# A change to a kernel

A Trainium2 kernel in raw Bass. Each change is traced through the code before it is run; then its result is given, and at the end why.

## The inputs

The reference program's inputs, by name, type and shape:

~~~text
x: float32 [32, 128, 256]
ctx_1024: float32 [32, 128, 256]
mask_BxS2_ik0: int32 [32, 128]
g_xattn: float32 [2]
g_ffn: float32 [2]
L0_xattn_W_Q: float32 [256, 256]
L0_xattn_b_Q: float32 [256]
L0_xattn_W_K: float32 [256, 256]
L0_xattn_b_K: float32 [256]
L0_xattn_W_V: float32 [256, 256]
L0_xattn_b_V: float32 [256]
L0_xattn_W_O: float32 [256, 256]
L0_xattn_b_O: float32 [256]
L0_ffn_router_w: float32 [256, 8]
L0_ffn_router_b: float32 [8]
L0_ffn_W1: float32 [8, 256, 1024]
L0_ffn_b1: float32 [8, 1024]
L0_ffn_W2: float32 [8, 1024, 256]
L0_ffn_b2: float32 [8, 256]
L1_xattn_Wq: float32 [256, 256]
L1_xattn_Wk: float32 [256, 256]
L1_xattn_Wv: float32 [256, 256]
L1_ffn_router_w: float32 [8, 256]
L1_ffn_w_gate: float32 [8, 512, 256]
L1_ffn_w_up: float32 [8, 512, 256]
L1_ffn_w_down: float32 [8, 256, 512]
~~~

## The kernel

This version passes the check below. Parts that the changes do not touch are left out, as marked.

~~~python
from contextlib import ExitStack
import numpy as np
import concourse.bass as bass
from concourse import mybir
F32 = mybir.dt.float32
F32R = mybir.dt.float32r
I32 = mybir.dt.int32
U32 = mybir.dt.uint32
ACT = mybir.ActivationFunctionType
ALU = mybir.AluOpType
AX = mybir.AxisListType
B, S, D, NH, DK = 32, 128, 256, 16, 16
T = B * S
E = 8
F0, F1 = 1024, 512
G = 4
NG = B // G
TS = 256
REG = T + TS
NT = (2 * T - E) // TS + E
ROW = D + 2
W0N = 2 * F0 + 8 * D + 8
W1N = 2 * 2 * F1 + 4 * D
EPS = 1e-5
JIT = 0.02
MAGIC = 0x5F3759DF
NEG_L, NEG_R = 320000.0, 3125.0
NPB, NPT = 3, 3
SHIFT = ((0, 0, 0, 0), (0, 0, 0, 0))
C_ID, C_UT, C_ONE, C_CAUS = 0, 128, 256, 384
C_IOTA = 512
C_REG = C_IOTA + 32
C_LT = C_REG + 32
C_TILE = C_LT + 64
C_TOK = C_TILE + NT - E
C_PAD = C_TOK + 2 * B
NC_ = C_PAD + ROW
def constants():
# ... lines 39 to 44 left out
    c[:, C_IOTA:C_IOTA + 32] = np.tile(np.arange(E), G)
    c[:, C_REG:C_REG + 32] = np.tile(np.arange(E) * REG, G)
# ... lines 47 to 55 left out
    def __init__(self, sem=None, val=None):
        self.sem, self.val, self.used = sem, val, False
class Queue:
    def __init__(self, sem):
        self.sem, self.ops = sem, []
    def __call__(self, fn, *waits):
        tok = Tok(self.sem)
        self.add(fn, waits, tok)
        return tok
    def dma(self, fn, done, *waits):
        tok = done.next()
        self.add(fn, waits, tok)
        return tok
    def add(self, fn, waits, tok):
        flat = []
        for w in waits:
            flat += [x for x in w if x is not None] if isinstance(w, (list, tuple)) else ([] if w is None else [w])
        for w in flat:
            w.used = True
        self.ops.append((fn, flat, tok))
    def number(self):
        n = 0
        for _, _, tok in self.ops:
            if tok.sem is self.sem and tok.used:
                n += 1
                tok.val = n
# ... lines 82 to 98 left out
    def __init__(self, sem):
        self.sem, self.n = sem, 0
    def next(self):
        self.n += 16
        return Tok(self.sem, self.n)
class Ring:
    def __init__(self, bufs):
        self.bufs, self.last, self.i = bufs, [[] for _ in bufs], -1
    def take(self):
        self.i = (self.i + 1) % len(self.bufs)
        was = self.last[self.i]
        self.last[self.i] = []
        return self.bufs[self.i], was, self.last[self.i]
def program(nc, A):
    ctx = ExitStack()
    with ctx:
        def sb(name, shape, dt=F32):
            return ctx.enter_context(nc.sbuf_tensor(name, shape, dt))
        def sem(name):
            return ctx.enter_context(nc.semaphore(name))
        def done(name):
            return Done(sem(name))
        xs_d = nc.dram_tensor("xs_scr", (E * REG, ROW), F32, kind="Internal").ap()
        ys_d = nc.dram_tensor("ys_scr", (2 * T, D), F32, kind="Internal").ap()
        xs1_d = nc.dram_tensor("xs1_scr", (E * REG, ROW), F32, kind="Internal").ap()
        ys1_d = nc.dram_tensor("ys1_scr", (2 * T, D), F32, kind="Internal").ap()
        cst = sb("cst", [128, NC_])
        X = sb("X", [128, B, D])
        KXR = sb("KXR", [128, 2 * 4096], F32R)
        PTR = sb("PTR", [128, 4096], F32R)
        VA = sb("VA", [128, 3, 2, NH, 17])
        WR = sb("WR", [128, 4, 2, 2, D], F32R)
        QR = sb("QR", [128, 2, 2, 2, 512], F32R)
# ... lines 132 to 134 left out
        XR = sb("XR", [128, 2, G, ROW])
        OT = sb("OT", [128, 2, 2, 2, 128], F32R)
        U4 = sb("U4", [128, 4 * ROW + 4 * D])
        MK = sb("MK", [128, 2, G, 128], F32R)
        IR = sb("IR", [128, 128], F32R)
# ... lines 140 to 142 left out
        bo = sb("bo", [128, D])
        gt = sb("gt", [128, 4])
        th = sb("th", [128, 4])
        xi = sb("xi", [128, 2, 2], I32)
        xg = sb("xg", [128, 2, 2])
        st6 = sb("st6", [128, 2, G, 6])
        mv = sb("mv", [128, 2, G, 2])
        rs = sb("rs", [128, 2, 4, G])
        rsi = sb("rsi", [128, 2, 2, G], I32)
        mx = sb("mx", [128, 4, 4])
        rec = sb("rec", [128, 2, NH])
        LG = sb("LG", [128, G, E])
        m8 = sb("m8", [128, G, 8])
        i8 = sb("i8", [128, G, 8], U32)
        i8f = sb("i8f", [128, 2, G])
        MM = sb("MM", [128, 2, G, E])
        SEL = sb("SEL", [128, G, E])
        rt = sb("rt", [128, 8, G, E])
        PX = sb("PX", [128, G, E])
        PM = sb("PM", [128, 2, G, E])
        PF = sb("PF", [128, 2, G])
        PI = sb("PI", [128, 2, 2, G], I32)
        GA = sb("GA", [128, 2, 2, B])
        CR = sb("CR", [128, B + 1, E])
# ... lines 167 to 173 left out
        KX = KXR[:, :].rearrange("p (r z m h k) -> p r z m h k", r=2, z=2, m=2, h=8)
        KXF = KXR[:, :].bitcast(F32).rearrange("p (r n) -> p r n", r=2)
        XS = QR[:, 0, :, 0, :]
        WH = KXR[:, 0:4096]
        WL = KXR[:, 4096:8192]
        HH = PTR[:, 0:2048].rearrange("p (f n) -> p f n", f=8)
        HL = PTR[:, 2048:4096].rearrange("p (f n) -> p f n", f=8)
        XT = PTR[:, 0:2048].rearrange("p (z t n) -> p z t n", z=2, t=2)
        CT = PTR[:, 2048:4096].rearrange("p (z t n) -> p z t n", z=2, t=2)
        b2s = XR[:, :, :, :].rearrange("p k g d -> p (k g d)")[:, 3 * 2 * D:4 * 2 * D].rearrange("p (r d) -> p r d", r=2)
        WS = XR[:, :, :, :].rearrange("p k g d -> p (k g d)")[:, 0:4 * 2 * D].rearrange("p (w t n) -> p w t n", w=4, t=2)
        KT = U1[:, 0:4096].bitcast(F32R).rearrange("p (r b z m k) -> p r b z m k", r=2, b=G, z=2, m=2)
        LT = U2[:, 0:1024].rearrange("p (t n) -> p t n", t=2)
        XN = U2[:, 1024:2048].rearrange("p (g d) -> p g d", g=G)
        XR2 = U2[:, 2040:4104].rearrange("p (k g d) -> p k g d", k=2, g=G)
        CX = U2[:, 2048:4096].rearrange("p (r t n) -> p r t n", r=2, t=2)
        PB = U3[:, 0:NPB * 512].rearrange("p (r h k) -> p r h k", r=NPB, h=4)
        PT = U3[:, NPB * 512:(NPB + NPT) * 512].rearrange("p (r h k) -> p r h k", r=NPT, h=4)
        MI = U3[:, 3072:3584].bitcast(I32).rearrange("p (g k) -> p g k", g=G)
        MF = U3[:, 3584:4096].rearrange("p (g k) -> p g k", g=G)
        HB = U3[:, 0:4096].rearrange("p (r f n) -> p r f n", r=2, f=8)
        YF = [u[:, i * 2048:(i + 1) * 2048].rearrange("p (k g d) -> p k g d", k=2, g=G) for u in (U1, U2, U3) for i in range(2)]
        YL = U4[:, 0:8 * D].rearrange("p (r k d) -> p r k d", r=4, k=2)
        ON = U4[:, 4 * D:6 * D].rearrange("p (r d) -> p r d", r=2)
        xt = U4[:, 0:4 * ROW].rearrange("p (r a d) -> p r a d", r=2, a=2)
        yo = U4[:, 4 * ROW:4 * ROW + 4 * D].rearrange("p (r a d) -> p r a d", r=2, a=2)
        PS = [ctx.enter_context(nc.psum_tensor(f"ps{i}", [128, 512], F32)) for i in range(8)]
# ... lines 201 to 220 left out
        def load(dst, src, d=d_w):
            tw.append(sp.dma(lambda e: e.dma_start(dst, src), d))
        xin = A["x"].rearrange("b s d -> s b d")
        t_x = {}
        def load_x(g):
            t_x[g] = sp.dma(lambda e: e.dma_start(X[:, g * G:(g + 1) * G, :], xin[:, g * G:(g + 1) * G, :]), d_x)
# ... lines 227 to 244 left out
        o_ring = Ring([PS[5]])
        def mm(out, lhsT, rhs, first, last):
            return lambda e: e.matmul(out, lhsT, rhs, start=first, stop=last)
        def halves(dst_h, dst_l, src, waits, waits_dst):
            th_ = act(lambda e: e.activation(dst_h, src, ACT.Copy), waits, waits_dst)
            return low(dst_h, dst_l, src, th_)
        def low(dst_h, dst_l, src, t_high, q=dve):
            return q(lambda e: e.tensor_tensor(dst_l, src, dst_h.bitcast(F32), ALU.subtract), t_high)
        def product(o, left, right, first, last, *waits):
            (wh, wl), (xh, xl) = left, right
            pe(mm(o, wh, xh, first, False), *waits)
            pe(mm(o, wh, xl, False, False))
            return pe(mm(o, wl, xh, False, last))
        last = {}
        def users(key):
            return last.setdefault(key, [])
        def fresh(key):
            was = last.get(key, [])
            last[key] = []
            return was
        def rsqrt_start(r, js, t_stats):
            v = rs[:, r, 0, js]
            t0 = dve(lambda e: e.tensor_scalar(v, mv[:, r, js, 1], EPS, None, ALU.add), t_stats, fresh(("rs", r, js.start)))
            t1 = dve(lambda e: e.tensor_scalar(rsi[:, r, 0, js], v.bitcast(I32), 1, None, ALU.arith_shift_right), t0)
            return dve(lambda e: e.tensor_scalar(rsi[:, r, 1, js], rsi[:, r, 0, js], -1.0, float(MAGIC), ALU.mult, ALU.add), t1)
        def rsqrt_steps(r, js, tc, n, q):
            v, y, a, b = (rs[:, r, i, js] for i in range(4))
            for k in n:
                cur = y if k else rsi[:, r, 1, js].bitcast(F32)
                ta = q(lambda e, c=cur: e.tensor_tensor(a, c, c, ALU.mult), tc)
                tb = q(lambda e: e.tensor_tensor(b, a, v, ALU.mult), ta)
                tb = q(lambda e: e.tensor_scalar(b, b, -0.5, 1.5, ALU.mult, ALU.add), tb)
                tc = q(lambda e, c=cur: e.tensor_tensor(y, c, b, ALU.mult), tb)
            return tc
        def attention_phase(L, t_ysc, also):
# ... lines 280 to 286 left out
            t_scat = []
            t_wq = dve(lambda e: e.tensor_scalar(WS[:, 0], WS[:, 0], -0.25, None, ALU.mult), t_wl[L])
            t_ws = []
            for i in range((4, 3)[L]):
# ... lines 291 to 293 left out
            def out_bias():
                if L == 1:
                    return
                bank, was, now = misc.take()
                tb = dve(lambda e: e.tensor_copy(ON[:, 0].rearrange("p (t n) -> p t n", t=2), bqk[:, 2, :, None].to_broadcast([128, 2, 128])), t_load)
                for t in range(2):
                    tp = pe(mm(bank[:, 0:D], ON[:, 0, t * 128:(t + 1) * 128], WS[:, 3, t], t == 0, t == 1), tb, was, t_load)
                users("xr").append(tp)
                users(("on", 0)).append(tp)
                t1 = dve(lambda e: e.tensor_tensor(bo[:, :], bo[:, :], bank[:, 0:D], ALU.add), tp)
                now.append(t1)
                t_bo.append(dve(lambda e: e.tensor_scalar(bo[:, :], bo[:, :], th[:, 0:1], None, ALU.mult), t1, t_th))
            put_off = []
            def load_y(b):
                r = b % 2
                stage[("yl", b)] = sp.dma(lambda e: e.dma_start(
                    YL[:, r], ys_d.rearrange("(k b p) d -> p b k d", k=2, p=128)[:, b]), d_yl[r],
                    t_ysc, fresh(("yl", r)))
            def add_y(b):
                r = b % 2
                t1 = (pool if b >= G else dve)(lambda e: e.tensor_tensor(YL[:, r, 0], YL[:, r, 0], YL[:, r, 1], ALU.add), stage[("yl", b)])
                t2 = dve(lambda e: e.tensor_tensor(X[:, b], X[:, b], YL[:, r, 0], ALU.add), t1)
                users(("yl", r)).append(t2)
                t_xup[("in", b)] = t2
            def load_ctx(g):
                r = g % 2
                stage[("ctx", g)] = sp.dma(lambda e: e.dma_start(
                    CX[:, r], A["ctx_t"].rearrange("(t p) n -> p t n", p=128)[:, :, g * 512:(g + 1) * 512]), d_ctx[r], fresh(("cx", r)))
                if L == 1:
                    stage[("mi", g)] = sp.dma(lambda e: e.dma_start(
                        MI[:, :, :], A["mask_BxS2_ik0"][g * G:(g + 1) * G, :].rearrange("b s -> (b s)").partition_broadcast(128)
                        .rearrange("p (b s) -> p b s", b=G)), d_mi, fresh("mi"))
            def stats1(b):
                g, j = b // G, b % G
                t1 = dve(lambda e: e.bn_stats(st6[:, 0, j], X[:, b]), t_x[g] if L == 0 else t_xup[("in", b)], fresh(("st", 0, j)))
                stage[("st1", b)] = dve(lambda e: e.bn_aggr(mv[:, 0, j], st6[:, 0, j]), t1, fresh(("mv", 0, j)))
            def scale1(g):
                stage[("rs1", g)] = rsqrt_start(0, slice(0, G), [stage[("st1", g * G + j)] for j in range(G)])
            def steps1(g, n):
                stage[("rs1", g)] = rsqrt_steps(0, slice(0, G), stage[("rs1", g)], n, pool if g else dve)
            def norm1(g):
                tl_ = []
                wx = fresh("xn")
                for j in range(G):
                    b = g * G + j
                    tl_.append(dve(lambda e, b=b, j=j: e.tensor_scalar(XN[:, j], X[:, b], mv[:, 0, j, 0:1], rs[:, 0, 1, j:j + 1], ALU.subtract, ALU.mult),
                                   stage[("rs1", g)], wx))
                    users(("mv", 0, j)).append(tl_[-1])
                users(("rs", 0, 0)).extend(tl_)
                t_ln1[g] = tl_
            def mask(g):
                if L == 0:
                    return
                r = g % 2
                ta = pool(lambda e: e.tensor_scalar(MF, MI, -NEG_R, NEG_R, ALU.mult, ALU.add), stage[("mi", g)], fresh("mf"))
                users("mi").append(ta)
                ca = cst[:, None, C_CAUS:C_CAUS + 128].to_broadcast([128, G, 128])
                stage[("mk", g)] = dve(lambda e: e.tensor_tensor(MK[:, r], MF, ca, ALU.add), ta, fresh(("mk", r)))
                users("mf").append(stage[("mk", g)])
            def transposed(src, t, waits_src):
                bank, was, now = misc.take()
                for j in range(G):
                    tp = pe(lambda e, j=j: e.transpose(bank[:, j * 128:(j + 1) * 128], src[:, j, t * 128:(t + 1) * 128], ident),
                            waits_src, was, t_load)
                return bank, tp, now
            def prep_t(g, t):
                bank, tp, now = transposed(XN[:, :, :], t, t_ln1[g])
                ta = act(lambda e: e.activation(XT[:, 0, t], bank[:, :], ACT.Copy), tp, fresh("xt"))
                users("xn").append(tp)
                def rest():
                    tl_ = low(XT[:, 0, t], XT[:, 1, t], bank[:, :], ta)
                    now.append(tl_)
                    stage.setdefault(("xt", g), []).append(tl_)
                put_off.append(rest)
            def prep_ct(g):
                r = g % 2
                ta = act(lambda e: e.activation(CT[:, 0], CX[:, r], ACT.Copy), stage[("ctx", g)], fresh("ct"))
                stage[("ct", g)] = low(CT[:, 0], CT[:, 1], CX[:, r], ta, pool if g else dve)
                users(("cx", r)).append(stage[("ct", g)])
            def proj(dh, dl, w, src, m, t_src, waits_dst, bias, into):
# ... lines 374 to 379 left out
                if L == 0:
                    ta = act(lambda e: e.activation(dh, o, ACT.Identity, bias=bias[:, m:m + 1]), tp, waits_dst, t_bq)
                else:
                    ta = act(lambda e: e.activation(dh, o, ACT.Copy), tp, waits_dst)
                def rest():
                    if L == 0:
                        tl_ = dve(lambda e: e.scalar_tensor_tensor(dl, o, bias[:, m:m + 1], dh.bitcast(F32), ALU.add, ALU.subtract), ta)
                    else:
                        tl_ = low(dh, dl, o, ta)
                    now.append(tl_)
                    into.append(tl_)
                put_off.append(rest)
                return tp
            def prep_q(g, m):
                q = [QR[:, g % 2, z, m].rearrange("p (b k) -> p b k", b=G) for z in range(2)]
                tp = proj(*q, 0, XT, m, stage[("xt", g)], fresh(("qt", g % 2)), bqk[:, 0, :], t_q.setdefault(g, []))
                users("xt").append(tp)
            def prep_k(g, m):
                r = g % 2
                tp = proj(KT[:, r, :, 0, m], KT[:, r, :, 1, m], 1, CT, m, stage[("ct", g)], fresh(("kt", r)), bqk[:, 1, :],
                          stage.setdefault(("kt", g), []))
                users("ct").append(tp)
            def spread_k(b):
                g, j = b // G, b % G
                r, v = g % 2, b % 2
                w = fresh(("kx", v))
                for h in range(8):
                    hs = slice(16 * h, 16 * h + 16)
                    tk = sp.dma(lambda e, h=h, hs=hs: e.dma_start(
                        KX[hs, v, :, :, h, :].rearrange("p z m k -> p (z m) k").bitcast(F32),
                        KT[hs, r, j].rearrange("p z m k -> p (z m) k").bitcast(F32)),
                        d_k[v], stage[("kt", g)], w, t_kz)
                users(("kt", r)).append(tk)
                t_k[b] = tk
# ... lines 414 to 426 left out
            def where(i):
                b = i // 4
                return b, b // G, b % G, (i // 2) % 2, i % 2
# ... lines 430 to 444 left out
            def maxima(i):
                bank, ts, now = t_s[i]
                r = i % 4
                t_m[i] = dve(lambda e: e.tensor_reduce(mx[:, r], bank[:, :].rearrange("p (h k) -> p h k", h=4), AX.X, ALU.min),
                             ts, fresh(("mx", r)))
            def shift(i):
                if not SHIFT[L][i % 4]:
                    return
                r, pb = i % 4, i % NPB
                bank, ts, now = t_s[i]
                t_m[i] = dve(lambda e: e.tensor_tensor(PB[:, pb], bank[:, :].rearrange("p (h k) -> p h k", h=4),
                                                       mx[:, r, :, None].to_broadcast([128, 4, 128]), ALU.subtract), t_m[i], fresh(("pb", pb)))
                now.append(t_m[i])
                users(("mx", r)).append(t_m[i])
            def probs(i):
                r, pb = i % 4, i % NPB
                bank, ts, now = t_s[i]
                if SHIFT[L][i % 4]:
                    t_p[i] = act(lambda e: e.activation(PB[:, pb], PB[:, pb], ACT.Exp, scale=-1.0), t_m[i])
                    return
                wp = fresh(("pb", pb))
                for h in range(4):
                    t_p[i] = act(lambda e, h=h: e.activation(PB[:, pb, h], bank[:, h * 128:(h + 1) * 128], ACT.Exp,
                                                             bias=mx[:, r, h:h + 1], scale=-1.0), t_m[i], wp)
                now.append(t_p[i])
                users(("mx", r)).append(t_p[i])
            def turn(i):
                pb = i % NPB
                bank, was, now = pt_ring.take()
                for h in range(4):
                    tp = pe(lambda e, h=h: e.transpose(bank[:, h * 128:(h + 1) * 128], PB[:, pb, h], ident), was, t_p[i])
                users(("pb", pb)).append(tp)
                t_pt[i] = (bank, tp, now)
            def turned(i):
                pr = i % NPT
                bank, tp, now = t_pt[i]
                t_pt[i] = act(lambda e: e.activation(PT[:, pr].rearrange("p h k -> p (h k)"), bank[:, :], ACT.Copy), tp, fresh(("pt", pr)))
                now.append(t_pt[i])
# ... lines 483 to 523 left out
                def rest():
                    stage[("ot", b)] = low(oh, ol, bank[:, 0:256], ta)
                    now.append(stage[("ot", b)])
                put_off.append(rest)
            def out_proj(b):
# ... lines 529 to 536 left out
                def rest():
                    t_xup[b] = dve(lambda e: e.scalar_tensor_tensor(X[:, b], bank[:, 0:256], gate_x, X[:, b], ALU.mult, ALU.add), tp, stage[("xb", b)])
                    now.append(t_xup[b])
                put_off.append(rest)
            def stats2(b):
                j = b % G
                t1 = dve(lambda e: e.bn_stats(st6[:, 1, j], X[:, b]), t_xup[b], fresh(("st", 1, j)))
                stage[("st2", b)] = dve(lambda e: e.bn_aggr(mv[:, 1, j], st6[:, 1, j]), t1, fresh(("mv", 1, j)))
            def xr_(g):
                return (XR, "xr") if g < NG - 1 else (XR2, "xr2")
            def of(g, js):
                n = js.stop - js.start
                return slice(g * G + js.start, g * G + js.stop), n, (g, js.start)
            def scale2(g, js):
                bs, n, k = of(g, js)
                stage[("rs2", k)] = rsqrt_start(1, js, [stage[("st2", b)] for b in range(bs.start, bs.stop)])
            def steps2(g, js, n):
                k = of(g, js)[2]
                stage[("rs2", k)] = rsqrt_steps(1, js, stage[("rs2", k)], n, dve if g == NG - 1 else pool)
            def norm2(g, js):
                bs, n, k = of(g, js)
                tl_ = []
                wx = fresh(xr_(g)[1]) if js.start == 0 else []
                for j in range(js.start, js.stop):
                    tl_.append(dve(lambda e, j=j: e.tensor_scalar(
                        xr_(g)[0][:, 0, j, 0:D], X[:, g * G + j], mv[:, 1, j, 0:1], rs[:, 1, 1, j:j + 1], ALU.subtract, ALU.mult),
                        stage[("rs2", k)], wx))
                    users(("mv", 1, j)).append(tl_[-1])
                    users(("rs", 1, js.start)).append(tl_[-1])
                stage[("xr", k)] = tl_
                stage[("wx", k)] = wx
            def copy2(g, js):
                bs, n, k = of(g, js)
                tl_, wx = stage[("xr", k)], stage[("wx", k)]
                more = [act(lambda e: e.activation(xr_(g)[0][:, 1, js, 0:D], xr_(g)[0][:, 0, js, 0:D], ACT.Copy), tl_[-1], wx)]
                for z in range(2):
                    tok = cst[:, C_TOK + z * B + bs.start:C_TOK + z * B + bs.stop]
                    more.append(pool(lambda e, z=z, tok=tok: e.tensor_scalar(xr_(g)[0][:, z, js, D:D + 1].rearrange("p g o -> p (g o)"),
                                                                             tok, 1.0, None, ALU.mult), wx, t_load))
                stage[("xr1", k)] = tl_ + more
            def logits(g, js, t):
                k = of(g, js)[2]
                bank, was, now = misc.take()
                cs = slice(js.start * 128, js.stop * 128)
                for j in range(js.start, js.stop):
                    tp = pe(lambda e, j=j: e.transpose(bank[:, j * 128:(j + 1) * 128], xr_(g)[0][:, 0, j, t * 128:(t + 1) * 128], ident),
                            stage[("xr", k)], was, t_load)
                ta = act(lambda e: e.activation(LT[:, t, cs], bank[:, cs], ACT.Copy), tp, fresh("lt") if js.start == 0 else None)
                now.append(ta)
                users(xr_(g)[1]).append(tp)
                stage.setdefault(("xt2", k), []).append(ta)
            def logits2(g, js):
                bs, n, k = of(g, js)
                bank, was, now = misc.take()
# ... lines 591 to 596 left out
                def rest():
                    w = fresh("lg") if js.start == 0 else None
                    if L == 0:
                        t = dve(lambda e: e.tensor_tensor(LG[:, js], lb, rb[:, None, :].to_broadcast([128, n, E]), ALU.add), tp, w, t_load)
                    else:
                        t = dve(lambda e: e.tensor_copy(LG[:, js], lb), tp, w)
                    now.append(t)
                    stage[("lg", k)] = t
                put_off.append(rest)
            def route(g, js):
                bs, n, k = of(g, js)
                t = stage[("lg", k)]
                first_ = js.start == 0
                tm = [dve(lambda e, j=j: e.max(m8[:, j], LG[:, j]), t) for j in range(js.start, js.stop)]
                ti = [dve(lambda e, j=j: e.max_index(i8[:, j], m8[:, j], LG[:, j]), tm[j - js.start]) for j in range(js.start, js.stop)]
                tf = dve(lambda e: e.tensor_copy(i8f[:, :, js].rearrange("p k g -> p g k"), i8[:, js, 0:2]), ti)
                io = cst[:, C_IOTA:C_IOTA + n * E].rearrange("p (g e) -> p g e", g=n)
                tk = [dve(lambda e, z=z: e.tensor_tensor(MM[:, z, js], io, i8f[:, z, js, None].to_broadcast([128, n, E]), ALU.is_equal),
                          tf, fresh(("mm", z)) if first_ else None) for z in range(2)]
                stage[("sel", k)] = dve(lambda e: e.tensor_tensor(SEL[:, js], MM[:, 0, js], MM[:, 1, js], ALU.add), tk, fresh("sel") if first_ else None)
                stage[("top", k)] = tm, tk
                users("lg").extend(ti)
            def gates(g, js):
                bs, n, key = of(g, js)
                t = stage[("lg", key)]
                tm, tk = stage[("top", key)]
                v1, v2 = m8[:, js, 0], m8[:, js, 1]
                w = fresh("rt") if js.start == 0 else None
                if L == 0:
                    a = rt[:, 0, js, 0]
                    t1 = dve(lambda e: e.tensor_tensor(a, v2, v1, ALU.subtract), tm, w)
                    stage[("gt", key)] = act(lambda e: e.activation(rt[:, 1, js, 0], a, ACT.Exp), t1)
                    return
                tneg = dve(lambda e: e.tensor_scalar(rt[:, 0, js], LG[:, js], -1.0, None, ALU.mult), t, w)
                tabs = dve(lambda e: e.tensor_tensor(rt[:, 0, js], LG[:, js], rt[:, 0, js], ALU.max), tneg)
                te = []
                for k in range(2):
                    vb = m8[:, js, k:k + 1].to_broadcast([128, n, E])
                    a, f, x_ = rt[:, 1 + 3 * k, js], rt[:, 2 + 3 * k, js], rt[:, 3 + 3 * k, js]
                    ta = dve(lambda e, a=a, vb=vb: e.tensor_tensor(a, LG[:, js], vb, ALU.subtract), tm, tabs)
                    tf1 = dve(lambda e, f=f, vb=vb: e.tensor_tensor(f, rt[:, 0, js], vb, ALU.max), tabs, tm)
                    tf2 = dve(lambda e, f=f: e.tensor_scalar(f, f, -JIT, None, ALU.mult), tf1)
                    tf3 = dve(lambda e, f=f, a=a: e.tensor_tensor(f, a, f, ALU.is_ge), tf2, ta)
                    ta2 = dve(lambda e, a=a: e.tensor_scalar(a, a, 0.0, None, ALU.min), tf3)
                    te.append(act(lambda e, a=a, x_=x_: e.activation(x_, a, ACT.Exp), ta2))
                    if k == 1:
                        tq = dve(lambda e, f=f: e.scalar_tensor_tensor(f, MM[:, 0, js], 0.0, f, ALU.is_equal, ALU.mult), tf3, tk)
                    users("lg").append(ta)
                stage[("gt", key)] = te, tq
            def gates2(g, js):
                gs, n, key = of(g, js)
                if L == 0:
                    t3 = dve(lambda e: e.tensor_scalar(rt[:, 2, js, 0], rt[:, 1, js, 0], 1.0, None, ALU.add), stage[("gt", key)])
                    t4 = dve(lambda e: e.reciprocal(GA[:, 0, 0, gs], rt[:, 2, js, 0]), t3)
                    t5 = dve(lambda e: e.tensor_tensor(GA[:, 0, 1, gs], GA[:, 0, 0, gs], rt[:, 1, js, 0], ALU.mult), t4)
                    users("rt").append(t5)
                    stage[("ga", key)] = [t4, t5]
                    return
                te, tq = stage[("gt", key)]
                for k in range(2):
                    f, x_ = rt[:, 2 + 3 * k, js], rt[:, 3 + 3 * k, js]
                    tg_ = dve(lambda e, f=f, x_=x_: e.tensor_tensor(x_, x_, f, ALU.mult), te[k], tq)
                    ts_ = dve(lambda e, x_=x_, k=k: e.tensor_reduce(rt[:, 7, js, k], x_, AX.X, ALU.add), tg_)
                    tr = dve(lambda e, k=k: e.reciprocal(GA[:, 1, k, gs], rt[:, 7, js, k]), ts_)
                    users("rt").append(tr)
                    stage.setdefault(("ga", key), []).append(tr)
            def rows2(g, js):
                gs, n, key = of(g, js)
                for k in range(2):
                    stage[("xr1", key)].append(dve(lambda e, k=k: e.tensor_scalar(
                        xr_(g)[0][:, k, js, D + 1:D + 2].rearrange("p g o -> p (g o)"), GA[:, L, k, gs], th[:, 2 + L:3 + L], None, ALU.mult),
                        stage[("ga", key)], stage[("wx", key)], t_th))
            def rank(g, js):
                bs, n, k = of(g, js)
                bank, was, now = misc.take()
                sv = SEL[:, js].rearrange("p g e -> p (g e)")
                pe(mm(bank[:, 0:n * E], cst[:, C_UT:C_UT + 128], sv, True, True), was, stage[("sel", k)])
                tp = pe(mm(bank[:, 32:32 + n * E], cst[:, C_ONE:C_ONE + 128], sv, True, True))
                users("sel").append(tp)
                stage[("rk", k)] = bank, now, tp
            def rank2(g, js):
                bs, n, k = of(g, js)
                bank, now, tp = stage[("rk", k)]
                tc = t_cr[-1]
# ... lines 681 to 692 left out
                stage[("pi", k)] = dve(lambda e: e.tensor_copy(PI[:, r, :, js], PF[:, :, js]), t4, fresh(("pi", r)) if js.start == 0 else None)
            def scatter(g, js, z, j):
                r, k = g % 2, of(g, js)[2]
                ts = pool.dma(lambda e: e.indirect_dma_start(
                    xsd, bass.IndirectOffsetOnAxis(ap=PI[:, r, z, j:j + 1], axis=0), xr_(g)[0][:, z, j, :], None),
                    d_sc[r], stage[("pi", k)], stage[("xr1", k)])
                if z == 1 and j == js.stop - 1:
                    users(xr_(g)[1]).append(ts)
                    users(("pi", r)).append(ts)
                    t_scat.append(ts)
            def free_xr2():
                users("xr2").extend(fresh(("cx", 0)) + fresh(("cx", 1)) + fresh("xn"))
            t_cr = [dve(lambda e: e.memset(CR[:, 0], 0.0))]
            NU = 4 * B
            work = {}
            def at(step, fn, *a, early=False):
                work.setdefault((step, early), []).append((fn, a))
            for g in range(NG):
                s0 = 16 * (g - 1)
                at(s0 - 4, load_ctx, g)
                if L == 0 and g:
                    at(s0 - 8, load_x, g)
                at(s0 - 2, prep_ct, g)
                at(s0 + 0, prep_k, g, 0)
                at(s0 + 2, prep_k, g, 1)
                for j in range(G):
                    b = g * G + j
                    at(4 * b - 8, spread_k, b)
                    if L == 1:
                        at(s0 - 5 + j, load_y, b)
                        at(s0 - 3 + j, add_y, b)
                    at(s0 - 2 + j, stats1, b)
                at(s0 + 2, scale1, g)
                at(s0 + 2, steps1, g, (0, 1))
                at(s0 + 3, steps1, g, (2,))
                at(s0 + 5, norm1, g)
                at(s0 + 5, mask, g)
                at(s0 + 6, prep_t, g, 0)
                at(s0 + 6, prep_t, g, 1)
                at(s0 + 8, prep_q, g, 0)
                at(s0 + 10, prep_q, g, 1)
                at(s0 + 12, prep_v, g, 0)
                at(s0 + 14, prep_v, g, 1)
                for j in range(G):
                    b = g * G + j
                    at(4 * b + 6, normal, b, early=True)
                    at(4 * b + 7, turn_o, b)
                    at(4 * b + 9, out_proj, b)
                    at(4 * b + 11, stats2, b)
                parts = [slice(0, G)] if g < NG - 1 else [slice(0, G - 1), slice(G - 1, G)]
                for js in parts:
                    e0 = 16 * g + 4 * js.stop + 8
                    e1, d = (e0 + 8, (2, 4, 5)) if g < NG - 2 else (e0 + 6, (1, 2, 3))
                    at(e0, scale2, g, js)
                    at(e0, steps2, g, js, (0, 1))
                    at(e0 + 1, steps2, g, js, (2,))
                    at(e0 + 3, norm2, g, js)
                    at(e0 + 4, copy2, g, js)
                    at(e0 + 4, logits, g, js, 0)
                    at(e0 + 5, logits, g, js, 1)
                    at(e1, logits2, g, js)
                    at(e1 + d[0], route, g, js)
                    at(e1 + d[0], gates, g, js)
                    at(e1 + d[1], rank, g, js)
                    at(e1 + d[1], gates2, g, js)
                    at(e1 + d[2], rows2, g, js)
                    at(e1 + d[2], rank2, g, js)
                    for n, (z, j) in enumerate([(z, j) for z in range(2) for j in range(js.start, js.stop)]):
                        at(e1 + d[2] + n // 2, scatter, g, js, z, j)
            at(16 * (NG - 1), free_xr2)
            at(1, out_bias)
            for step, fn in also:
                at(step, fn)
            first, end = min(k[0] for k in work), max(k[0] for k in work)
            def on(fn, i):
                if 0 <= i < NU:
                    fn(i)
# ... lines 770 to 785 left out
        def pad_rows(L, t_cr):
            xsd = (xs_d, xs1_d)[L]
            t17 = dve(lambda e: e.tensor_tensor(tl[:, 3], CR[:, B], cst[:, C_REG:C_REG + E], ALU.add), t_cr)
            t18 = dve(lambda e: e.tensor_copy(pdi[:, :], tl[:, 3]), t17)
            pad = cst[:, C_PAD:C_PAD + ROW]
            def pads(x, q):
                def put(e):
                    v = e.value_load(pdi[0:1, x:x + 1], min_val=0, max_val=E * REG - TS)
                    return e.dma_start(xsd[bass.ds(v, TS), :].rearrange("(a p) d -> p a d", a=2),
                                       pad[:, None, :].to_broadcast([128, 2, ROW]))
                return q.dma(put, d_pad[x], t18, t_load)
            return pads
# ... lines 798 to 819 left out
        def moe_phase(L):
            xsd, ysd = (xs_d, xs1_d)[L], (ys_d, ys1_d)[L]
            WB = [U1, U2]
            WN = (W0N, W1N)[L]
            wsrc = A[("wpack0", "wpack1")[L]]
            NF = (8, 4)[L]
# ... lines 826 to 832 left out
            NQ, FW = O2 // (F0, F1)[L], (F0, F1)[L] // 2
            dn = [(x, x + NF * D // 2) for x in (O2, O2 + NF * D // 2)]
            def fetch(i, t_tl, *waits):
                r = i % 2
                def w(e):
                    v = i if i < E else e.value_load(tvi[0:1, 0, i - E:i - E + 1], min_val=0, max_val=E - 1)
                    return e.dma_start(WB[r][:, 0:WN], wsrc[bass.ds(v, 1)].rearrange("e p n -> p (e n)"))
                t_wt[i] = [sp.dma(w, d_fw[r], t_tl if i >= E else None, fresh(("w", r)), *waits)]
            def fetch_x(i, t_tl, *waits):
                r = i % 2
                def xl(e):
                    v = i * REG if i < E else e.value_load(tvi[0:1, 1, i - E:i - E + 1], min_val=0, max_val=E * REG - TS)
                    return e.dma_start(xt[:, r], xsd[bass.ds(v, TS), :].rearrange("(a p) d -> p a d", a=2))
                t_xl[i] = sp.dma(xl, d_fx[r], t_tl if i >= E else None, fresh(("xtile", r)), *waits)
            def fetch_b2(i, t_tl, *waits):
                r = i % 2
                def w2(e):
                    v = i if i < E else e.value_load(tvi[0:1, 0, i - E:i - E + 1], min_val=0, max_val=E - 1)
                    return e.dma_start(b2s[:, r], A["L0_ffn_b2"][bass.ds(v, 1)].rearrange("e n -> (e n)").partition_broadcast(128))
                if L == 0:
                    t_b2[i] = sp.dma(w2, d_b2[r], t_tl if i >= E else None, fresh(("b2", r)), *waits)
            def split(i, part, waits):
                def of(w):
                    if part in up:
                        return w[:, 0:O2].rearrange("p (q f) -> p q f", q=NQ)[:, :, part * FW:(part + 1) * FW]
                    return w[:, part[0]:part[1]]
                src, wh, wl = of(WB[i % 2]), of(WH), of(WL)
                th_ = act(lambda e: e.activation(wh, src, ACT.Copy), t_wt[i], waits)
                q = pool if part in (up[0], dn[1]) else dve
                tl_ = q(lambda e: e.tensor_tensor(wl, src, wh.bitcast(F32), ALU.subtract), th_)
                users(("w", i % 2)).append(tl_)
                return tl_
# ... lines 865 to 879 left out
            def up_parts(i, z, t, f):
                r = i % 2
                c = z * 2 * F1 + t * (F0, F1)[L] + f * 128
                return ((WH[:, c:c + 128], WL[:, c:c + 128]),
                        (XS[:, 0, t * 256:t * 256 + 256], XS[:, 1, t * 256:t * 256 + 256]))
# ... lines 885 to 923 left out
            def parts_of_h(r, f, t_h):
                w = t_down.get("last", t_first.get("hh"))
                th_ = dve(lambda e: e.tensor_copy(HH[:, f:f + 2], HB[:, r, f:f + 2]), t_h, w)
                tl_ = dve(lambda e: e.tensor_tensor(HL[:, f:f + 2], HB[:, r, f:f + 2], HH[:, f:f + 2].bitcast(F32), ALU.subtract), th_)
                users(("hb", r)).append(tl_)
                return tl_
# ... lines 930 to 962 left out
            def first_weights():
                fetch(0, None, fresh(("kt", 0)), fresh(("kt", 1)))
            def first_split(n):
                if n == 0:
                    t_first["kx"] = fresh(("kx", 0)) + fresh(("kx", 1))
                t_first.setdefault(parts[n][0], []).append(split(0, parts[n][1], t_first["kx"]))
# ... lines 969 to 998 left out
                    def half_way():
                        if i + 1 < NT:
                            t_up[i + 1].append(split(i + 1, 0, t_hid[i][0]))
# ... lines 1002 to 1017 left out
        def everything(*qs):
            out = []
            for q in qs:
                for _, _, tok in reversed(q.ops):
                    if tok.sem is q.sem:
                        out.append(tok)
                        break
            return out
# ... lines 1026 to 1031 left out
        for key in (("cx", 0), ("cx", 1), "mi", "mf", "lt", "xn", "xt", "ct", ("on", 0), ("on", 1), ("qt", 0), ("qt", 1), ("kt", 0), ("kt", 1), *(("pb", i) for i in range(NPB)), *(("pt", i) for i in range(NPT))):
# ... lines 1033 to 1063 left out
        def _(e):
            sp.play(e)
        @block.gpsimd
        def _(e):
            pool.play(e)
        @block.scalar
        def _(e):
            act.play(e)
            e.wait_ge(d_out.sem, d_out.n)
        @block.vector
        def _(e):
            dve.play(e)
        @block.tensor
        def _(e):
            pe.play(e)
def kernel(**inputs):
# ... lines 1080 to 1084 left out
    def rows(w):
        e, k, n = w.shape
        return w.reshape(e, k // 128, 128, n).transpose(0, 2, 1, 3).reshape(e, 128, -1)
    def flip(w):
        return w.transpose(0, 2, 1)
# ... lines 1090 to 1105 left out
    for n, a in data.items():
        a = _np.ascontiguousarray(a)
        arrays[f"in_{n}"] = a
        aps[n] = nc.dram_tensor(f"in_{n}", a.shape, _mybir.dt.from_np(a.dtype), kind="ExternalInput").ap()
    aps["out"] = nc.dram_tensor("out_0", (B, S, D), _mybir.dt.float32, kind="ExternalOutput").ap()
# ... lines 1111 to 1114 left out
~~~

## The check

Each version is built for the chip and then run in the instruction-level simulator with its race detector on. The run must end, and the outputs must be finite and agree with the reference within bounds. A version can fail by a data race, a semaphore race, a deadlock, NaN or inf, wrong values, a read of memory that it has not written, or a refusal by the build. The simulator fills memory that was never written with NaN and refuses most reads of bytes that still belong to an earlier tile. The race detector takes semaphore waits and drains, with what follows from them, as order. Queue order serves between TensorE's matmuls and transposes, except in the row-tile case below; on another engine it does not order a compute instruction's write after an earlier compute instruction's read, whatever the distance. It also counts as data races, when nothing orders them, two engines on one PSUM bank and 32-partition quadrant, reads included; two matmuls from different row tiles of one tiling mode into one bank and quadrant; and two Pool instructions in which different Q7 cores both read or both write the same 16 partitions, the cores being counted from each operand's start partition. A wait on an engine's compute instruction covers its earlier compute instructions. Most reads of SBUF or PSUM bytes last written under another tensor's name are refused, padding included.

## Change 1, to the kernel above

~~~diff
--- before.py
+++ after.py
@@ -337,7 +337,7 @@
                 for j in range(G):
                     b = g * G + j
                     tl_.append(dve(lambda e, b=b, j=j: e.tensor_scalar(XN[:, j], X[:, b], mv[:, 0, j, 0:1], rs[:, 0, 1, j:j + 1], ALU.subtract, ALU.mult),
-                                   stage[("rs1", g)], wx))
+                                   stage[("rs1", g)], stage[("st1", g * G + j)], wx))
                     users(("mv", 0, j)).append(tl_[-1])
                 users(("rs", 0, 0)).extend(tl_)
                 t_ln1[g] = tl_
@@ -560,7 +560,7 @@
                 for j in range(js.start, js.stop):
                     tl_.append(dve(lambda e, j=j: e.tensor_scalar(
                         xr_(g)[0][:, 0, j, 0:D], X[:, g * G + j], mv[:, 1, j, 0:1], rs[:, 1, 1, j:j + 1], ALU.subtract, ALU.mult),
-                        stage[("rs2", k)], wx))
+                        stage[("rs2", k)], stage[("st2", g * G + j)], wx))
                     users(("mv", 1, j)).append(tl_[-1])
                     users(("rs", 1, js.start)).append(tl_[-1])
                 stage[("xr", k)] = tl_
@@ -616,33 +616,40 @@
                 stage[("sel", k)] = dve(lambda e: e.tensor_tensor(SEL[:, js], MM[:, 0, js], MM[:, 1, js], ALU.add), tk, fresh("sel") if first_ else None)
                 stage[("top", k)] = tm, tk
                 users("lg").extend(ti)
-            def gates(g, js):
+            def gates(g, js, k):
                 bs, n, key = of(g, js)
                 t = stage[("lg", key)]
                 tm, tk = stage[("top", key)]
-                v1, v2 = m8[:, js, 0], m8[:, js, 1]
-                w = fresh("rt") if js.start == 0 else None
                 if L == 0:
-                    a = rt[:, 0, js, 0]
-                    t1 = dve(lambda e: e.tensor_tensor(a, v2, v1, ALU.subtract), tm, w)
-                    stage[("gt", key)] = act(lambda e: e.activation(rt[:, 1, js, 0], a, ACT.Exp), t1)
+                    if k == 0:
+                        a = rt[:, 0, js, 0]
+                        t1 = dve(lambda e: e.tensor_tensor(a, m8[:, js, 1], m8[:, js, 0], ALU.subtract), tm, fresh("rt") if js.start == 0 else None)
+                        stage[("gr", key)] = t1
                     return
-                tneg = dve(lambda e: e.tensor_scalar(rt[:, 0, js], LG[:, js], -1.0, None, ALU.mult), t, w)
-                tabs = dve(lambda e: e.tensor_tensor(rt[:, 0, js], LG[:, js], rt[:, 0, js], ALU.max), tneg)
-                te = []
-                for k in range(2):
-                    vb = m8[:, js, k:k + 1].to_broadcast([128, n, E])
-                    a, f, x_ = rt[:, 1 + 3 * k, js], rt[:, 2 + 3 * k, js], rt[:, 3 + 3 * k, js]
-                    ta = dve(lambda e, a=a, vb=vb: e.tensor_tensor(a, LG[:, js], vb, ALU.subtract), tm, tabs)
-                    tf1 = dve(lambda e, f=f, vb=vb: e.tensor_tensor(f, rt[:, 0, js], vb, ALU.max), tabs, tm)
-                    tf2 = dve(lambda e, f=f: e.tensor_scalar(f, f, -JIT, None, ALU.mult), tf1)
-                    tf3 = dve(lambda e, f=f, a=a: e.tensor_tensor(f, a, f, ALU.is_ge), tf2, ta)
-                    ta2 = dve(lambda e, a=a: e.tensor_scalar(a, a, 0.0, None, ALU.min), tf3)
-                    te.append(act(lambda e, a=a, x_=x_: e.activation(x_, a, ACT.Exp), ta2))
-                    if k == 1:
-                        tq = dve(lambda e, f=f: e.scalar_tensor_tensor(f, MM[:, 0, js], 0.0, f, ALU.is_equal, ALU.mult), tf3, tk)
-                    users("lg").append(ta)
-                stage[("gt", key)] = te, tq
+                if k == 0:
+                    tneg = dve(lambda e: e.tensor_scalar(rt[:, 0, js], LG[:, js], -1.0, None, ALU.mult), t, fresh("rt") if js.start == 0 else None)
+                    stage[("abs", key)] = dve(lambda e: e.tensor_tensor(rt[:, 0, js], LG[:, js], rt[:, 0, js], ALU.max), tneg)
+                tabs = stage[("abs", key)]
+                vb = m8[:, js, k:k + 1].to_broadcast([128, n, E])
+                a, f = rt[:, 1 + 3 * k, js], rt[:, 2 + 3 * k, js]
+                ta = dve(lambda e: e.tensor_tensor(a, LG[:, js], vb, ALU.subtract), tm, tabs)
+                tf1 = dve(lambda e: e.tensor_tensor(f, rt[:, 0, js], vb, ALU.max), tabs, tm)
+                tf2 = dve(lambda e: e.tensor_scalar(f, f, -JIT, None, ALU.mult), tf1)
+                tf3 = dve(lambda e: e.tensor_tensor(f, a, f, ALU.is_ge), tf2, ta)
+                if k == 1:
+                    tf3 = dve(lambda e: e.scalar_tensor_tensor(f, MM[:, 0, js], 0.0, f, ALU.is_equal, ALU.mult), tf3, tk)
+                    users(("mm", 0)).append(tf3)
+                ta2 = dve(lambda e: e.tensor_scalar(a, a, 0.0, None, ALU.min), tf3)
+                users("lg").append(ta)
+                stage.setdefault(("gr", key), []).append((ta2, tf3))
+            def gates_exp(g, js):
+                key = of(g, js)[2]
+                if L == 0:
+                    stage[("gt", key)] = act(lambda e: e.activation(rt[:, 1, js, 0], rt[:, 0, js, 0], ACT.Exp), stage[("gr", key)])
+                    return
+                stage[("gt", key)] = [
+                    (act(lambda e, k=k: e.activation(rt[:, 3 + 3 * k, js], rt[:, 1 + 3 * k, js], ACT.Exp), ta2), tf3)
+                    for k, (ta2, tf3) in enumerate(stage[("gr", key)])]
             def gates2(g, js):
                 gs, n, key = of(g, js)
                 if L == 0:
@@ -652,10 +659,9 @@
                     users("rt").append(t5)
                     stage[("ga", key)] = [t4, t5]
                     return
-                te, tq = stage[("gt", key)]
                 for k in range(2):
                     f, x_ = rt[:, 2 + 3 * k, js], rt[:, 3 + 3 * k, js]
-                    tg_ = dve(lambda e, f=f, x_=x_: e.tensor_tensor(x_, x_, f, ALU.mult), te[k], tq)
+                    tg_ = dve(lambda e, f=f, x_=x_: e.tensor_tensor(x_, x_, f, ALU.mult), *stage[("gt", key)][k])
                     ts_ = dve(lambda e, x_=x_, k=k: e.tensor_reduce(rt[:, 7, js, k], x_, AX.X, ALU.add), tg_)
                     tr = dve(lambda e, k=k: e.reciprocal(GA[:, 1, k, gs], rt[:, 7, js, k]), ts_)
                     users("rt").append(tr)
@@ -726,7 +732,7 @@
                 at(s0 + 2, steps1, g, (0, 1))
                 at(s0 + 3, steps1, g, (2,))
                 at(s0 + 5, norm1, g)
-                at(s0 + 5, mask, g)
+                at(s0 + 8, mask, g)
                 at(s0 + 6, prep_t, g, 0)
                 at(s0 + 6, prep_t, g, 1)
                 at(s0 + 8, prep_q, g, 0)
@@ -742,23 +748,26 @@
                 parts = [slice(0, G)] if g < NG - 1 else [slice(0, G - 1), slice(G - 1, G)]
                 for js in parts:
                     e0 = 16 * g + 4 * js.stop + 8
-                    e1, d = (e0 + 8, (2, 4, 5)) if g < NG - 2 else (e0 + 6, (1, 2, 3))
+                    d = (4, 5, 6, 8, 10, 11, 13, 14, 16, 11, 12) if g < NG - 2 else (3, 4, 5, 6, 7, 7, 7, 7, 8, 8, 9)
                     at(e0, scale2, g, js)
                     at(e0, steps2, g, js, (0, 1))
                     at(e0 + 1, steps2, g, js, (2,))
-                    at(e0 + 3, norm2, g, js)
-                    at(e0 + 4, copy2, g, js)
-                    at(e0 + 4, logits, g, js, 0)
-                    at(e0 + 5, logits, g, js, 1)
-                    at(e1, logits2, g, js)
-                    at(e1 + d[0], route, g, js)
-                    at(e1 + d[0], gates, g, js)
-                    at(e1 + d[1], rank, g, js)
-                    at(e1 + d[1], gates2, g, js)
-                    at(e1 + d[2], rows2, g, js)
-                    at(e1 + d[2], rank2, g, js)
+                    at(e0 + d[0], norm2, g, js)
+                    at(e0 + d[1], copy2, g, js)
+                    at(e0 + d[1], logits, g, js, 0)
+                    at(e0 + d[2], logits, g, js, 1)
+                    at(e0 + d[3], logits2, g, js)
+                    at(e0 + d[4], route, g, js)
+                    at(e0 + d[5], gates, g, js, 0)
+                    at(e0 + d[6], gates, g, js, 1)
+                    at(e0 + d[9], rank, g, js)
+                    at(e0 + d[7], gates_exp, g, js)
+                    at(e0 + d[8], gates2, g, js)
+                    at(e0 + d[10], rank2, g, js)
+                    e1 = e0 + max(d[8], d[10])
+                    at(e1, rows2, g, js)
                     for n, (z, j) in enumerate([(z, j) for z in range(2) for j in range(js.start, js.stop)]):
-                        at(e1 + d[2] + n // 2, scatter, g, js, z, j)
+                        at(e1 + n // 2, scatter, g, js, z, j)
             at(16 * (NG - 1), free_xr2)
             at(1, out_bias)
             for step, fn in also:
~~~

### Trace

1. The diff, in order.
- `norm1`: extra wait `stage[("st1", g * G + j)]`. Reads `mv[:, 0, j]`.
- `norm2`: extra wait `stage[("st2", g * G + j)]`. Reads `mv[:, 1, j]` and writes XR/XR2.
- `gates` is split by k, and its ACT part goes to `gates_exp`. Touches `rt`, `LG`, `m8`, `MM[:, 0]` and the key `("mm", 0)`.
- `gates2`: takes the pair (ACT token, `tf3`) for each k.
- `mask` moves from s0+5 to s0+8. Touches MI, MF, MK.
- The tail schedule is rebuilt: for g < NG-2, `norm2` moves from e0+3 to e0+4 and the scatters from e0+13.. to e0+16... For the last two groups `norm2` stays at e0+3.

2. `norm1`. Both waits are on earlier tokens: `stats1` of group g is at s0-2..s0+1 and `norm1` at s0+5. The next group's `stats1` comes at s0+14, after its readers are registered in `users(("mv", 0, j))`. Closed.

3. `gates` at L = 1. Are all stage keys set before they are read? For g < NG-2: `route` e0+10, `gates` k=0 e0+11, k=1 e0+13, `gates_exp` e0+14, `gates2` e0+16 (d[4]=10, d[5]=11, d[6]=13, d[7]=14, d[8]=16). For the last two groups: 7, 7, 7, 7, 8. At the equal step 7 insertion order gives route? d[4]=7, d[5]=7, d[6]=7, d[7]=7, and the code inserts `route`, `gates` 0, `gates` 1, `rank`, `gates_exp`. Keys are set in that order.

4. A recount of the indices, since step 3 misreads them: d = (4, 5, 6, 8, 10, 11, 13, 14, 16, 11, 12) gives d[3]=8 `logits2` and d[4]=10 `route`, as stated. The short tuple is (3, 4, 5, 6, 7, 7, 7, 7, 8, 8, 9), so `logits2` is at 6, `rank` at d[9]=8 and `rank2` at 9. `rank` comes after `route` in both cases. Corrected.

5. Operands of the gates. `a = rt[:, 1 + 3k]`, `f = rt[:, 2 + 3k]`, `x_ = rt[:, 3 + 3k]` give planes 1,2,3 and 4,5,6, and the sum is in plane 7, inside the 8 of `rt`. `tf3` reads `a` before `ta2` clamps it. Is that write-after-read ordered? For k=1, `ta2` no longer follows the first `tf3` alone but waits on the final one, which waited on the first. Closed. The rebinding of `tf3` inside one call affects tokens only; the lambdas capture `f` and `a` of their own call. All are SBUF operands on DVE or ACT, as legal as before.

6. `rt` reuse. `gates` 0 of g+1 is at e0+27 and `gates2` of g at e0+16, so `fresh("rt")` holds its users. For g = NG-2, whose own e0 is 16 later than that of NG-3, `gates` is at its e0+7 and NG-3's `gates2` at that e0+0. Closed by `users("rt").append(tr)`. `MM[:, 0]`: `route` of g+1 is at e0+26, after `gates` 1 at e0+13, which registers in `("mm", 0)`.

7. `mask`. MI of group g is loaded at s0-4 and the next load is at s0+12, after s0+8, with `users("mi")` set. MK is needed from step 16g-4 = s0+12. The left-out `scores` is its reader. The printed order leaves room.

8. XR reuse. Scatters for g < NG-2 run at e0+16 + n//2, n = 0..7, so e0+16..e0+19. The next `norm2` is at e0+20, or e0+19 for g+1 = NG-2, where the scatter was inserted earlier. The last scatter is in `users("xr")` before `fresh`. This closes by `users(xr_(g)[1]).append(ts)`.

9. `rank` and its bank: held from `rank` to `rank2`, one step, as before. `rank2` calls stay in group order for `t_cr[-1]`: for the last group's parts, e0+9 at js.stop 3 and 4 differ by 4 steps. The body of `rank2` is partly left out.

10. Now `mv[:, 1, j]` against the moved `norm2`. Question: is group g's mean still there when `norm2(g)` reads it? Steps, with e0 = 16g + 4*4 + 8 = 16g+24: `norm2(g)` at 16g+28. `stats2(b)` is at `4 * b + 11`. For b = 4(g+1), j = 0: 16g+16+11 = 16g+27. Numbers: g = 0 gives `stats2(4)` at 27 and `norm2(0)` at 28. g = 3 gives `stats2(16)` at 75 and `norm2(3)` at 76. g = 5 (NG-3) gives `stats2(24)` at 107 and `norm2(5)` at 108. g = 6 (NG-2) with d[0] = 3 gives both at 123, where `norm2(6)` was inserted while g was 6 and `stats2(28)` while g was 7. Before the change every group had that tie, and insertion order put the read first.

11. What does the write wait for? `bn_aggr(mv[:, 0+1, 0], ...)` of batch 4 takes `fresh(("mv", 1, 0))`. Only `norm2` appends to this key, and `norm2(0)` has not been called at step 27, so nothing protects its read. The write goes into the DVE list ahead of the reader. `mv[:, 1, 0]` holds batch 4's mean and variance when `norm2(0)` takes `mv[:, 1, 0, 0:1]`.

12. Is the pair ordered at all? `norm2(0)` for j = 0 waits on `stage[("rs2", k)]`, a Pool token made at e0+1 = 25 from DVE work of step 24; on `stage[("st2", 0)]`, made at step 11; and on `wx`, the XR users, empty or older. None of these comes after batch 4's `bn_aggr`. The added st2 wait names batch g*G+j, the old write, not the intruding one. Queue order does not cover it: the Trainium skill's page "VectorE: DVE Perf Modes" warns that DRAIN does not make a same-engine read-after-write safe, a [P,1] statistic used as the next op's scalar operand being its own example. Could another DVE wait between them close it? The work of step 27 after `stats2(4)` is `turn_o(5)`, whose `low` waits on an ACT copy. Whether that ACT copy follows something that waited on a later DVE token depends on the step loop and `turn_o`, which are left out.

13. Does the scale escape? `scale2(0)` read the variances at step 24, before the overwrite, so `rs` is right and only the mean is wrong. `scale2`'s read against the new write is ordered, since `bn_aggr` waits on its `bn_stats`, a DVE token of step 27. The damage touches the first batch of groups 0..5 in both layers: a wrong mean feeds the XR rows, the logits and the routing. If the pair is ordered after all, this is finite and wrong.

14. Weighing. The fault is the read of `mv[:, 1, 0, 0:1]` in `norm2(g)` after `stats2(4(g+1))` has been queued, certain on every schedule for g < NG-2. No printed wait stands between that `bn_aggr` and the read, so the race detector is expected to report it before outputs are compared. If an unseen wait happens to order them, wrong values follow instead. The forecast is a data race on `mv`, with wrong values second.

Verdict before the run: it fails with a data race (chance of passing: 4 in 100).

### Result

The version failed with a data race.

~~~text
RaceCondition: Single-core race (core 0)
READ(mv) without proper synchronization with prior op WRITE(mv) which is DVE instruction #153, but this READ is only synchronized with DVE instructions through #152.
Prior Instruction I-10351 : DVE BNStatsAggregate wait:S[s_dve]>=152 out=[dt.float32@mv_set+8:[[16, 128], [1, 2]]] in=[dt.float32@st6_set+24:[[48, 128], [1, 6]]]  update:S[s_dve]++1
Current Instruction I-10357 : DVE TensorScalarPtr wait:S[s_pool]>=46 out=[dt.float32@XR_set:[[2064, 128], [1, 256]]] in=[dt.float32@X_set:[[8192, 128], [1, 256]], dt.float32@mv_set+8:[[16, 128], [1, 1]], dt.float32@rs_set+20:[[32, 128], [1, 1]]] op0=AluOpType.subtract reverse0=False op1=AluOpType.mult reverse1=False apply_transpose=False is_tensor_scalar_addr=False is_scalar_tensor_tensor=False is_tensor_tensor_scan=False negate_second_output=False  update:S[s_dve]++1
~~~

## Trying a fix

Steps 10 to 12 found it. The message's prior write `mv_set+8`, DVE #153, is `stats2`'s `bn_aggr`; the current read is `norm2`, whose Pool wait 46 carries DVE only through #152. `norm2` must be queued before the next group's `stats2`; `d[0]` is the line at fault.

~~~diff
--- before.py
+++ after.py
@@ -749,5 +749,5 @@
                 for js in parts:
                     e0 = 16 * g + 4 * js.stop + 8
-                    d = (4, 5, 6, 8, 10, 11, 13, 14, 16, 11, 12) if g < NG - 2 else (3, 4, 5, 6, 7, 7, 7, 7, 8, 8, 9)
+                    d = (3, 5, 6, 8, 10, 11, 13, 14, 16, 11, 12) if g < NG - 2 else (3, 4, 5, 6, 7, 7, 7, 7, 8, 8, 9)
                     at(e0, scale2, g, js)
                     at(e0, steps2, g, js, (0, 1))
~~~

`norm2(g)` returns to 16g+27, inserted before `stats2(4(g+1))`, so it reads the right mean and its token reaches `fresh(("mv", 1, 0))`. The last XR scatters, at e0+19, tie with the next `norm2` but were inserted first and registered. The new rest of the tail stays. The risk is a second fault in the moved `rank` and `rank2`, whose `misc` bank is held over steps with partly unprinted users. Chance of passing: 85 in 100.

The patched version passed the check.

The pass confirms the order at 16g+27; the patched version was not run on a chip. It cures the fault and gives up the one-step delay of `norm2` in groups 0 to 5. "whose Pool wait 46 carries DVE only through #152" is false: that Pool token is of step 25, and #152 is what `bn_aggr` itself waits for, at step 27. "must be queued before" is too strong: a separate place for the next mean also serves.

## Why change 1 failed

Reader lists are filled at call time, so `fresh` protects only readers called before it. In the passing kernel `norm2` and the next group's `stats2` fell on one step and `norm2` was inserted first; with `d[0]` = 4 it is called one step after that write. A wait for the write would end the race but still read the wrong mean. The rule comes from the message; the Trainium skill's VectorE page agrees that the DRAIN does not make a same-engine read-after-write safe. A chip would be harmed: the reader would usually take batch 4's mean (not run).

The trace in hindsight. Steps 10 to 12 decided it.

Step 3 lists "`route`, `gates` 0, `gates` 1, `rank`, `gates_exp`" at one step; `rank` is at `d[9]` = 8, as step 4 corrects. Step 10's "every group had that tie" holds for groups 0 to 6; group 7 has no following group, and its first part had `norm2` at 135.

Step 12 left open whether the unprinted step loop and `turn_o` put a later DVE wait between the two; the message settles that nothing did. Steps 7 and 9 leaned on the left-out `scores` and `rank2`; the patched version's clean run supports them. Step 13's wrong values were not run.

To carry over. When a consumer is moved later, or a writer earlier, in a step schedule whose reader lists are filled at call time, compare the consumer's step with the next writer of each buffer it reads; a writer called first sees a list without that reader, and a wait on the old producer does not help.
